# A change to a kernel

A Trainium2 kernel in raw Bass. Each change is traced through the code before it is run; then its result is given, and at the end why.

## The inputs

The reference program's inputs, by name, type and shape:

~~~text
L0_attn_hidden: float32 [16, 256, 128]
L0_attn_W_ctrl: float32 [128, 864]
L0_attn_b_ctrl: float32 [864]
L0_attn_W_block: float32 [64, 2, 2]
L0_attn_qconv_w: float32 [128, 4]
L0_attn_kconv_w: float32 [128, 4]
L0_attn_vconv_w: float32 [128, 4]
L0_attn_rms_m_w: float32 [8]
L0_attn_rms_v_w: float32 [128]
L0_attn_W_out: float32 [256, 128]
L0_attn_b_out: float32 [128]
L0_ffn_w_gate: float32 [352, 128]
L0_ffn_w_up: float32 [352, 128]
L0_ffn_w_down: float32 [128, 352]
~~~

## The kernel

This version passes the check below. Parts that the changes do not touch are left out, as marked.

~~~python
import concourse.bass as bass
from concourse import mybir
from contextlib import ExitStack
NB, NT, D = 16, 256, 128
NH, HD = 16, 8
# ... lines 6 to 11 stand in the diff
NG = NTOK // 128
QB = 16
HH = 8
LO = D // HH
NZ = 6
# ... lines 17 to 19 left out
def build(nc, hidden, wcols, bcols, conv_rows, conv_cols, wblk, wffn_gate, wffn_up, wffn_down,
# ... lines 21 to 23 left out
    MUL, ADD, SUB = ALU.mult, ALU.add, ALU.subtract
    with ExitStack() as ctx:
# ... lines 26 to 33 left out
        ident = sb("ident", [128, 128])
# ... lines 35 to 38 left out
        W_UG, W_ANG, W_CAND, W_Q, W_AB, W_OG = 0, 128, 256, 384, 768, 800
# ... lines 40 to 55 left out
        HID = [sb(f"HID{p}", [128, NG * F]) for p in range(2)]
        HM = sb("HM", [128, NG * F])
        wq_src = HID[1][:, 0:NWQ]
        PQ = sb("PQ", [128, 2, NM, 128])
# ... lines 60 to 68 left out
        XN = [sb(f"XN{p}", [128, NG, 128]) for p in range(2)]
# ... lines 70 to 72 left out
        XH, XM = sb("XH", [128, 512]), sb("XM", [128, 512])
# ... lines 74 to 76 left out
        h_s = sb("h_s", [128, 4, NG * F // QB])
        HQT = [sb(f"HQT{i}", [128, 3, 128]) for i in range(2)]
# ... lines 79 to 83 left out
        XNT = [sb(f"XNT{p}", [128, NB, CT]) for p in range(2)]
# ... lines 85 to 88 left out
        OC = sb("OC", [128, 2, NTOK])
        VSQ = V2
        LB = [sb(f"LB{p}", [128, LO, NZ, CT]) for p in range(2)]
        ABL = [sb(f"ABL{p}", [128, 4, CT]) for p in range(2)]
        SQ = sb("SQ", [128, LO, 2 * CT])
        ss, sr = sb("ss", [128, 2, 2 * CT]), sb("sr", [128, 2, 2 * CT])
        QK = [sb(f"QK{p}", [128, LO, 2, CT]) for p in range(2)]
        PR = sb("PR", [128, 2, LO, NM])
        CQ = sb("CQ", [128, 2, 2, NM])
        BC = [sb(f"BC{p}", [128, 2, 2, NM]) for p in range(2)]
        GA = [sb(f"GA{p}", [128, 2, NM]) for p in range(2)]
        A1B0 = sb("A1B0", [128, 2, NM])
        T1, T2 = sb("T1", [128, LO, NM]), sb("T2", [128, LO, NM])
        KH = [sb(f"KH{p}", [128, NM, 2, LO]) for p in range(2)]
        S = sb("S", [128, 2 * NM + 1, 2, HD, HD])
        MP = sb("MP", [128, 2, LO, HD])
        PD = sb("PD", [128, 2, 2, HD])
        DT = [sb(f"DT{p}", [128, NM, 2, LO]) for p in range(2)]
        OP = sb("OP", [128, 2, 128])
        OS = sb("OS", [128, 128])
        VP = sb("VP", [128, LO, 3])
        R = sb("R", [128, 2, NM, LO])
        TD = sb("TD", [128, NM, LO])
        RS = SQ[:, :, :].rearrange("q l t -> q (l t)")[:, 0:2 * NM * LO]
        rm, rq = sb("rm", [128, 64]), sb("rq", [128, 64])
        RO = [sb(f"RO{p}", [128, LO, CT]) for p in range(2)]
        VH = [sb(f"VH{p}", [128, HH, 3, CT]) for p in range(2)]
# ... lines 116 to 121 stand in the diff
            "wt_transposed", "wt_copied"))
        x_in, xr_in, z_st, ro_st, oc_in, out_st = (sem(n) for n in (
            "x_loaded", "residual_loaded", "z_stored", "reads_stored", "outs_loaded", "out_stored"))
# ... lines 125 to 131 stand in the diff
        block = ctx.enter_context(nc.Block())
        def num(ch):
            return 2 * ch[0] + ch[1]
        def move(ch, d):
            return ch[0] + (ch[1] + d) // 2, (ch[1] + d) % 2
        def past(value):
            return not isinstance(value, int) or value > 0
        def counts(eng, *values):
            return [x if isinstance(x, int) else eng.snap(eng.to_reg(x)) for x in values]
        def steps_of(eng, ch):
            start = num(ch) * CT if isinstance(ch[0], int) else (num(ch) * CT) % NT
            return bass.ds(start if isinstance(start, int) else eng.snap(eng.to_reg(start), min_val=0, max_val=NT - CT), CT)
        def run_chunks(eng, before, body, after):
# ... lines 145 to 147 left out
            with eng.Fori(1, NC // 2 - 1) as i:
                body((i, 0), None)
                body((i, 1), None)
            for c in (NC - 2, NC - 1):
                body((c // 2, c % 2), c)
            after()
        def has(c, d):
            return c is None or 0 <= c + d < NC
        def bcast(ap, axis, n):
            shape = list(ap.shape)
            shape.insert(axis, n)
            return ap.unsqueeze(axis).broadcast_to(shape)
# ... lines 160 to 162 left out
        def _(sp):
# ... lines 164 to 177 left out
            def store_rest(ch):
# ... lines 179 to 181 left out
                sp.wait_ge(s["f_evac"], n_f_evac)
                sp.wait_ge(s["rc_done"], n_rc_done)
# ... lines 184 to 189 left out
            def load_qkv(ch):
# ... lines 191 to 193 left out
                if past(n_state):
                    sp.wait_ge(s["state"], n_state)
                if past(n_vec):
                    sp.wait_ge(s["vec"], n_vec)
                if past(n_prepb):
                    sp.wait_ge(s["prepb"], n_prepb)
                sp.dma_start(LB[p][:, :, 0:3, :].rearrange("q l n t -> q l (n t)"),
                             zscr[p, 0].rearrange("b (h l) n t -> (b h) l (n t)", l=LO)).then_inc(lb_qkv[p], 16)
            def load_rest(ch):
# ... lines 203 to 205 left out
                sp.dma_start(LB[p][:, :, 3:6, :].rearrange("q l n t -> q l (n t)"),
                             zscr[p, 1].rearrange("b (h l) n t -> (b h) l (n t)", l=LO)).then_inc(lb_in[p], 16)
# ... lines 208 to 221 left out
            def relay_reads(ch):
                (k, p), c = ch, num(ch)
                n_reads, n_ro_st, n_fin_m = counts(sp, 6 * c + 6, 16 * c + 16, c)
                sp.wait_ge(s["reads"], n_reads)
# ... lines 226 to 253 left out
            def body(ch, c):
                nxt, nxt2, prv, prv2 = move(ch, 1), move(ch, 2), move(ch, -1), move(ch, -2)
# ... lines 256 to 273 left out
            def after():
                last = (NC // 2 - 1, 1)
# ... lines 276 to 281 left out
        def _(pool):
            g = nc.gpsimd
            def quant_scaled(src, xh, rs, blocks, semaphore, value):
                return g.tensor_tensor(xh.rearrange("q (n b) -> q n b", b=QB), src.rearrange("q (n b) -> q n b", b=QB),
                                       bcast(rs, 2, QB), MUL).then_inc(semaphore, 1)
            def quant_round(xh, xm, sc, dsem, dval, psem, base, n):
                pool.wait_ge(dsem, dval)
                g.tensor_tensor(xh, xh, xm, ADD).then_inc(psem, 1)
                pool.wait_ge(psem, base + 2)
                g.tensor_tensor(xh, xh, xm, SUB).then_inc(psem, 1)
# ... lines 292 to 298 left out
            def x_round(ch):
                c = num(ch)
                quant_round(XH[:, :], XM[:, :], None, s["qxd"], 6 * c + 6, s["qxp"], 4 * c, 512)
                g.tensor_tensor(XH[:, :].rearrange("q (n b) -> q n b", b=QB), XH[:, :].rearrange("q (n b) -> q n b", b=QB),
                                bcast(xq_s[:, 1, :], 2, QB), MUL).then_inc(s["qxp"], 1)
            def h_scaled(ch):
                c = num(ch)
                pool.wait_ge(s["qhd"], 6 * c + 4)
                quant_scaled(HID[ch[1]][:, :], HID[ch[1]][:, :], h_s[:, 3, :], 88, s["qhp"], 0)
            def h_round(ch):
                c = num(ch)
                quant_round(HID[ch[1]][:, :], HM[:, :], None, s["qhd"], 6 * c + 6, s["qhp"], 4 * c, NG * F)
                g.tensor_tensor(HID[ch[1]][:, :].rearrange("q (n b) -> q n b", b=QB), HID[ch[1]][:, :].rearrange("q (n b) -> q n b", b=QB),
                                bcast(h_s[:, 1, :], 2, QB), MUL).then_inc(s["qhp"], 1)
# ... lines 313 to 322 left out
            def prepb_norm(ch):
                c, p = num(ch), ch[1]
                base = 14 * c
                pool.wait_ge(s["ri_ready"], c + 1)
                if past(NM * (c - 1)):
                    pool.wait_ge(s["state"], NM * (c - 1))
                if past(6 * (c - 2) + 4):
                    pool.wait_ge(s["reads"], 6 * (c - 2) + 4)
                lb = LB[p][:, :, 0:2, :].rearrange("q (h i) n t -> q h i (n t)", i=HD)
                g.tensor_tensor(QK[p][:, :, :, :].rearrange("q (h i) n t -> q h i (n t)", i=HD), lb,
                                bcast(sr[:, :, :], 2, HD), MUL).then_inc(s["prepb"], 1)
                pool.wait_ge(s["prepb"], base + 1)
                if past(c):
                    pool.wait_ge(s["cq_ready"], c)
                qk = QK[p]
                g.tensor_tensor(PR[:, 0], odd(qk, 0, 1), even(qk, 0, 1), MUL).then_inc(s["prepb"], 1)
                g.tensor_tensor(PR[:, 1], even(qk, 0, 0), even(qk, 0, 1), MUL).then_inc(s["prepb"], 1)
            def prepb_pair(ch):
# ... lines 341 to 346 left out
                st = s["prepb"]
                g.tensor_tensor(GA[p][:, :, :], a0, a1, MUL).then_inc(st, 1)
                g.tensor_tensor(A1B0[:, :, :], a1, b0, MUL).then_inc(st, 1)
                pool.wait_ge(s["cq_ready"], c + 1)
                g.tensor_tensor(BC[p][:, :, :, :], CQ[:, :, :, :], bcast(b0, 1, 2), MUL).then_inc(st, 1)
# ... lines 352 to 354 left out
                kh = KH[p][:, :, :, :].rearrange("q m x (h i) -> q x h i m", i=HD)
                bc = BC[p][:, 0]
# ... lines 357 to 361 left out
                pool.wait_ge(st, base + 10)
                g.tensor_tensor(k1, k1, T1[:, :, :], SUB).then_inc(st, 1)
                g.tensor_tensor(heads(T2[:, :, :]), heads(v0), coef(bc), MUL).then_inc(st, 1)
                pool.wait_ge(st, base + 12)
                g.tensor_tensor(v1, v1, T2[:, :, :], SUB).then_inc(st, 1)
# ... lines 367 to 378 stand in the diff
                if past(2 * c):
                    pool.wait_ge(s["rd_red"], 2 * c)
                reads_times(ch, 1, 0, NM, NM * p + 1)
            def reads_even(ch):
# ... lines 383 to 391 stand in the diff
                if past(16 * c):
                    pool.wait_ge(ro_st, 16 * c)
                for x in range(2):
                    g.tensor_tensor(RO[p][:, :, x:CT:2].rearrange("q (h j) m -> q m h j", j=HD),
                                    R[:, x].rearrange("q m (h j) -> q m h j", j=HD),
                                    bcast(rq[:, x * 32:x * 32 + 32].rearrange("q (m h) -> q m h", h=2), 3, HD),
                                    MUL).then_inc(s["reads"], 1)
            def angle_rest(ch):
# ... lines 400 to 403 left out
                g.tensor_tensor(YA[:, :], YA[:, :], YN[:, :], SUB).then_inc(s["f_ready"], 1)
            def ret_cand(ch):
# ... lines 406 to 409 left out
                g.tensor_tensor(Z[:, 5, :], RET[:, :], CAND[:, :], MUL).then_inc(s["rc_done"], 1)
# ... lines 411 to 417 left out
            def finish(ch):
                (k, p), c = ch, num(ch)
                pool.wait_ge(s["sm"], c + 2)
# ... lines 421 to 424 left out
                g.tensor_tensor(SM[:, :], SM[:, :], XR[:, :, :].rearrange("q g d -> q (g d)"), ADD)\
                    .then_inc(s["out_ready"], 1)
            def before():
                g.memset(wq_src[:, 0:768], 0.0).then_inc(cst, 1)
                g.memset(ident[:, :], 0.0).then_inc(cst, 1)
# ... lines 430 to 434 left out
                g.memset(S[:, 2 * NM:2 * NM + 1], 0.0).then_inc(cst, 1)
# ... lines 436 to 438 left out
                for buffer, free in ((SM, out_st), (V2, s["sm"]), (XR[:, :, :].rearrange("q g d -> q (g d)"), s["out_ready"])):
                    g.memset(buffer[:, :], 0.0).then_inc(free, 64 if free is out_st else 1)
# ... lines 441 to 444 left out
                g.tensor_tensor(wq_h[:, :].rearrange("q (n b) -> q n b", b=QB), wq_src[:, :].rearrange("q (n b) -> q n b", b=QB),
                                bcast(wq_s[:, 3, :], 2, QB), MUL).then_inc(cact, 1)
                pool.wait_ge(cvd, 6)
                g.tensor_tensor(wq_h[:, :], wq_h[:, :], wq_m[:, :], ADD).then_inc(cact, 1)
                pool.wait_ge(cact, 2)
                g.tensor_tensor(wq_h[:, :], wq_h[:, :], wq_m[:, :], SUB).then_inc(cact, 1)
                pool.wait_ge(cact, 3)
                g.tensor_tensor(wq_src[:, :].rearrange("q (n b) -> q n b", b=QB), wq_h[:, :].rearrange("q (n b) -> q n b", b=QB),
                                bcast(wq_s[:, 1, :], 2, QB), MUL).then_inc(cact, 1)
# ... lines 454 to 457 left out
            def body(ch, c):
                nxt, nxt2, prv, prv2 = move(ch, 1), move(ch, 2), move(ch, -1), move(ch, -2)
                if c == 0:
                    angle_rest(nxt)
                if has(c, -1):
                    reads_odd(prv)
# ... lines 464 to 467 left out
                if has(c, -1):
                    h_round(prv)
                if has(c, -1):
                    reads_even(prv)
# ... lines 472 to 479 left out
                if has(c, -1):
                    reads_norm(prv)
                if has(c, 2):
                    ret_cand(nxt2)
# ... lines 484 to 493 stand in the diff
                finish(last)
            run_chunks(pool, before, body, after)
        @block.scalar
        def _(act):
# ... lines 498 to 509 left out
            def ln_normal(ch):
# ... lines 511 to 516 left out
                for t in range(NG):
                    a.activation(XN[p][:, t, :], X[:, t, :], ACT.Identity, bias=ln_sd[p][:, t, 2:3],
                                 scale=ln_sd[p][:, t, 1:2]).then_inc(s["xn_ready"], 1)
            def copy_xnt(ch):
# ... lines 521 to 524 left out
                a.activation(XNT[p][:, :, :], PJ[0][:, :].rearrange("q (b t) -> q b t", t=CT), ACT.Copy)\
# ... lines 526 to 539 left out
            def evac_cand(ch):
                c = num(ch)
                act.wait_ge(s["pj_done"], 10 * c + 3)
                if past(c):
                    act.wait_ge(s["rc_done"], c)
                a.activation(CAND[:, :], PJ[0][:, :], ACT.Silu, bias=b_all[:, 2:3]).then_inc(s["pj_evac"], 1)
# ... lines 546 to 552 left out
            def sine(ch):
# ... lines 554 to 557 left out
                a.activation(YA[:, :], YA[:, :], ACT.Sin, scale=6.283185).then_inc(s["sc_ready"], 1)
            def evac_gates(ch):
                (k, p), c = ch, num(ch)
                act.wait_ge(s["pj_done"], 10 * c + 7)
                if past(2 * c):
                    act.wait_ge(s["f_evac"], 2 * c)
                if past(c):
                    act.wait_ge(s["rc_done"], c)
                a.activation(UPD[:, :], PJ[0][:, :], ACT.Sigmoid, bias=b_all[:, 0:1])
                a.activation(RET[:, :], PJ[0][:, :], ACT.Sigmoid, bias=neg_bug[:, :], scale=-1.0).then_inc(s["pj_evac"], 1)
# ... lines 568 to 570 left out
                a.activation(AB[:, :], PJ[1][0:32, :], ACT.Sigmoid, bias=b_all[0:32, 6:7]).then_inc(s["pj_evac"], 1)
# ... lines 572 to 577 left out
            def squares(ch):
                (k, p), c = ch, num(ch)
                act.wait_ge(lb_qkv[p], 16 * k + 16)
                if past(c):
                    act.wait_ge(s["ss_ready"], c)
                if past(c - 2):
                    act.wait_ge(s["rms_sum"], c - 2)
                a.activation(SQ[:, :, :], LB[p][:, :, 0:2, :].rearrange("q l n t -> q l (n t)"), ACT.Square)\
                    .then_inc(s["sq_ready"], 1)
            def norms_sqrt(ch):
                c = num(ch)
                act.wait_ge(s["ss_ready"], c + 1)
                if past(14 * (c - 1) + 1):
                    act.wait_ge(s["prepb"], 14 * (c - 1) + 1)
                a.activation(sr[:, :, :], ss[:, :, :], ACT.Sqrt, bias=eps[:, 1:2]).then_inc(s["st_ready"], 1)
            def copy_xqt(ch):
# ... lines 594 to 597 left out
                a.activation(XQT[:, :], XT_B[:, :], ACT.Copy).then_inc(s["xqt"], 1)
# ... lines 599 to 604 left out
            def copy_ht(ch, t):
                c = num(ch)
                act.wait_ge(s["ht_tr"], NG * c + t + 1)
                if past(NG * c + t - 1):
                    act.wait_ge(s["dn"], NG * c + t - 1)
                a.activation(HQT[t % 2][:, 0:2, :], HT_B[:, 0:256].rearrange("q (n d) -> q n d", d=128), ACT.Copy)
                a.activation(HQT[t % 2][0:F - 256, 2, :], HT_B[0:F - 256, 256:384], ACT.Copy).then_inc(s["ht"], 1)
            def silu_down(ch):
                c = num(ch)
                act.wait_ge(s["dn"], NG * c + NG)
# ... lines 615 to 634 stand in the diff
                c = num(ch)
                act.wait_ge(s["rms_sum"], c + 1)
                if past(6 * c):
                    act.wait_ge(s["reads"], 6 * c)
                a.activation(rq[:, :], rm[:, :], ACT.Sqrt, bias=eps[:, 2:3]).then_inc(s["rms_sd"], 1)
            def vec_square(ch):
                (k, p), c = ch, num(ch)
                act.wait_ge(ov_in, 16 * c + 16)
                act.wait_ge(s["sm"], c + 1)
                a.activation(VSQ[:, :], OC[:, 1, :], ACT.Square, scale=D ** -0.5).then_inc(s["vsq"], 1)
            def vec_sqrt(ch):
                c = num(ch)
                act.wait_ge(s["fin_v"], c + 1)
                a.activation(v_s[:, 0, :], VV, ACT.Sqrt, bias=eps[:, 2:3]).then_inc(s["vsd"], 1)
            def vec_scale(ch):
                c = num(ch)
                act.wait_ge(s["vinv"], c + 1)
                act.wait_ge(s["sm"], c + 1)
                for t in range(NG):
                    ins = a.activation(V2[:, t * 128:(t + 1) * 128], V_B[:, t * 128:(t + 1) * 128], ACT.Copy,
                                       scale=v_s[:, 1, t:t + 1])
                ins.then_inc(s["v2"], 1)
# ... lines 657 to 663 left out
            def before():
# ... lines 665 to 691 left out
                for n in range(2):
                    act.wait_ge(wt_tr, n + 1)
                    a.activation(w_gu[:, n, :], (GATE_B, UP_B)[n][:, 0:F], ACT.Copy).then_inc(wt_ev, 1)
                act.wait_ge(wt_tr, 3)
                a.activation(w_dn[:, 0:2, :], XT_B[:, 0:256].rearrange("q (n d) -> q n d", d=128), ACT.Copy)
                a.activation(w_dn[0:F - 256, 2, :], XT_B[0:F - 256, 256:384], ACT.Copy).then_inc(wt_ev, 1)
            def body(ch, c):
                nxt, nxt2, prv, prv2 = move(ch, 1), move(ch, 2), move(ch, -1), move(ch, -2)
# ... lines 700 to 720 left out
                if has(c, -2):
                    vec_square(prv2)
                    vec_sqrt(prv2)
                    vec_scale(prv2)
# ... lines 725 to 732 left out
                if has(c, -1):
                    reads_square(prv)
# ... lines 735 to 737 left out
                if has(c, -1):
                    reads_sqrt(prv)
                if has(c, 2):
                    evac_gates(nxt2)
                if has(c, -1):
                    for t in range(NG):
                        copy_ht(prv, t)
                    silu_down(prv)
                if has(c, -2):
# ... lines 747 to 763 stand in the diff
                vec_scale(last)
                store_out(last)
                act.wait_ge(out_st, 64 * NC + 64)
            run_chunks(act, before, body, after)
        @block.vector
        def _(dve):
# ... lines 770 to 786 left out
            def quant_scale(src, q, ds, base):
                v.tensor_reduce(q[:, 0, :], src.rearrange("q (n b) -> q n b", b=QB), AX.X, ALU.max,
# ... lines 789 to 810 left out
            def h_scale(ch):
                c = num(ch)
                dve.wait_ge(s["hmul"], NG * c + NG)
                if past(4 * c):
                    dve.wait_ge(s["qhp"], 4 * c)
                quant_scale(HID[ch[1]][:, :], h_s, s["qhd"], 6 * c)
            def h_magic(ch):
# ... lines 818 to 832 stand in the diff
                if past(NG * (c - 1)):
                    dve.wait_ge(s["ht_tr"], NG * (c - 1))
                v.tensor_tensor(HID[ch[1]][:, t * F:(t + 1) * F], SG[t % 2][:, :], UP_B[:, 0:F], MUL).then_inc(s["hmul"], 1)
            def sumsq(ch):
                c = num(ch)
                dve.wait_ge(s["sq_ready"], c + 1)
                if past(c):
                    dve.wait_ge(s["st_ready"], c)
                v.tensor_reduce(ss[:, :, :], SQ[:, :, :].rearrange("q (h i) t -> q h t i", i=HD), AX.X, ADD)\
                    .then_inc(s["ss_ready"], 1)
            def inv_norms(ch):
                c = num(ch)
                dve.wait_ge(s["st_ready"], c + 1)
                v.reciprocal(sr[:, :, :], sr[:, :, :]).then_inc(s["ri_ready"], 1)
            def pair_dots(ch):
                c = num(ch)
                dve.wait_ge(s["prepb"], 14 * c + 3)
                if past(14 * (c - 1) + 6):
                    dve.wait_ge(s["prepb"], 14 * (c - 1) + 6)
                v.tensor_reduce(CQ[:, :, :, :].rearrange("q x h m -> q (x h) m"),
                                PR[:, :, :, :].rearrange("q x (h i) m -> q (x h) m i", i=HD), AX.X, ADD)\
                    .then_inc(s["cq_ready"], 1)
            def angle_round(ch):
# ... lines 856 to 859 left out
                v.tensor_scalar(YN[:, :], YA[:, :], ROUND_INT, ROUND_INT, ADD, SUB).then_inc(s["n_ready"], 1)
            def rotations(ch):
# ... lines 862 to 865 left out
                for f in range(2):
                    dve.wait_ge(s["pj_done"], 10 * c + 9 + f)
                    v.tensor_tensor(Z[:, 3 + f, :], PJ[f][:, :], UPD[:, :], MUL).then_inc(s["f_evac"], 1)
# ... lines 869 to 879 left out
            def vec_inv(ch):
                c = num(ch)
                dve.wait_ge(s["vsd"], c + 1)
                v.reciprocal(v_s[:, 1, :], v_s[:, 0, :]).then_inc(s["vinv"], 1)
            def final_sum(ch):
# ... lines 885 to 888 left out
                v.tensor_tensor(SM[:, :], M_B[:, :], V2[:, :], ADD).then_inc(s["sm"], 1)
            def vec_step(ch, t, part):
                (k, p), c = ch, num(ch)
                n = CT * c + t
                if part == 0:
# ... lines 894 to 896 left out
                    v.tensor_tensor(VP[:, :, :].rearrange("q (g e) f -> q g e f", e=2),
                                    LB[p][:, :, 3:6, t].rearrange("q (g e) f -> q g e f", e=2),
                                    bcast(prev, 2, 2), MUL).then_inc(s["vprod"], 1)
# ... lines 900 to 903 left out
            def pair_step(ch, m, fill):
# ... lines 905 to 907 left out
                slot = 2 * NM if (p == 0 and m == 0) else NM * p + m
                t0 = 2 * m
                if past(n):
                    dve.wait_ge(s["state"], n)
                state = bcast(S[:, slot].rearrange("q h i j -> q (h i) j"), 1, 2)
                v.tensor_tensor(MP[:, :, :, :], state, bcast(qk[:, :, 1, t0:t0 + 2].rearrange("q l t -> q t l"), 3, HD),
                                MUL).then_inc(s["prod"], 1)
                vec_step(ch, t0, 0)
                dve.wait_ge(s["prod"], n + 1)
                v.tensor_reduce(PD[:, :, :, :].rearrange("q x h j -> q (x h) j"),
                                MP[:, :, :, :].rearrange("q x (h i) j -> q (x h) j i", i=HD), AX.X, ADD)\
                    .then_inc(s["pred"], 1)
                vec_step(ch, t0, 1)
                dve.wait_ge(s["pred"], n + 1)
                v.tensor_tensor(DT[p][:, m, :, :], lb[:, :, 2, t0:t0 + 2].rearrange("q l t -> q t l"),
                                PD[:, :, :, :].rearrange("q x h j -> q x (h j)"), SUB).then_inc(s["delta"], 1)
                fill(m)
                dve.wait_ge(s["delta"], n + 1)
                v.tensor_tensor(OP[:, :, :].rearrange("q x (h i j) -> q (x h) i j", i=HD, j=HD),
                                bcast(KH[p][:, m, :, :].rearrange("q x (h i) -> q (x h) i", i=HD), 3, HD),
                                bcast(DT[p][:, m, :, :].rearrange("q x (h j) -> q (x h) j", j=HD), 2, HD), MUL)\
                    .then_inc(s["outer"], 1)
                vec_step(ch, t0 + 1, 0)
                dve.wait_ge(s["outer"], n + 1)
                v.tensor_tensor(OS[:, :], OP[:, 0, :], OP[:, 1, :], ADD).then_inc(s["osum"], 1)
                vec_step(ch, t0 + 1, 1)
                dve.wait_ge(s["osum"], n + 1)
                if m == NM - 1:
                    if past(7 * (c - 1) + 3):
                        dve.wait_ge(s["reads"], 6 * (c - 1) + 3)
                for hl in range(2):
                    ins = v.scalar_tensor_tensor(S[:, NM * p + m + 1, hl].rearrange("q i j -> q (i j)"),
                                                 S[:, slot, hl].rearrange("q i j -> q (i j)"), GA[p][:, hl, m:m + 1],
                                                 OS[:, hl * 64:(hl + 1) * 64], MUL, ADD)
                ins.then_inc(s["state"], 1)
            def before():
# ... lines 944 to 948 left out
                v.tensor_scalar(ang_bias[0:64, :], b_all[0:64, 1:2], 1.0 / TWO_PI, 0.25, MUL, ADD)
# ... lines 950 to 952 left out
                for n in range(QKV):
                    v.tensor_tensor(w_tap[:, n], bcast(w_all[:, W_Q + 128 * n:W_Q + 128 * n + 128], 1, TAPS), conv_row[:, n], MUL)
                v.tensor_copy(tap_sum[:, :, 3], conv_col[:, :, 3]).then_inc(cact_d, 1)
                for j in (2, 1, 0):
                    dve.wait_ge(cact_d, 3 - j)
                    v.tensor_tensor(tap_sum[:, :, j], tap_sum[:, :, j + 1], conv_col[:, :, j], ADD).then_inc(cact_d, 1)
                dve.wait_ge(cact_d, 4)
                v.tensor_tensor(conv_bias[:, :, :], tap_sum[:, :, :], bcast(b_all[:, 3:6], 2, TAPS), MUL)
                v.tensor_scalar(neg_bug[:, :], b_all[:, 0:1], -1.0, None, MUL)
                v.tensor_tensor(half[:, :], ident[:, 0:64], ident[:, 64:128], ADD).then_inc(cact_d, 1)
# ... lines 963 to 967 left out
                for n in range(2):
                    ins = v.tensor_scalar(w_os[:, n, :], w_o[:, n, :], rms_cols[:, n:n + 1], None, MUL)
                ins.then_inc(cv, 1)
# ... lines 971 to 976 left out
                dve.wait_ge(cact, 1)
                quant_magic(wq_h[:, :], wq_m[:, :], cvd, 0)
                angle_round((0, 0))
                rotations((0, 0))
                sumsq((0, 0))
# ... lines 982 to 990 stand in the diff
                        if m == 0:
                            angle_round(nxt)
                        if m == 3:
                            rotations(nxt)
                    if m == 0 and has(c, 2):
# ... lines 996 to 1004 left out
                        if m == 5:
                            angle_round(nxt2)
                        if m == 14:
                            rotations(nxt2)
# ... lines 1009 to 1036 stand in the diff
                for m in range(NM):
# ... lines 1038 to 1045 stand in the diff
                vec_inv(last)
                final_sum(last)
            run_chunks(dve, before, body, after)
        @block.tensor
        def _(pe):
            mm, tr = nc.tensor.matmul, nc.tensor.transpose
            def turn(c, u):
                if u < 2:
                    if past(2 * c - 1 + u):
                        pe.wait_ge(s["f_evac"], 2 * c - 1 + u)
# ... lines 1056 to 1059 left out
            def transpose_xn(ch):
# ... lines 1061 to 1063 left out
                for t in range(NG):
                    ins = tr(PJ[0][:, t * 128:(t + 1) * 128], XN[p][:, t, :], ident[:, :])
                ins.then_inc(s["pj_done"], 1)
            def project(ch, u, col, first=False):
# ... lines 1068 to 1071 left out
                if col < 0:
                    o = PJ[u % 2][:, :].rearrange("q (b t) -> q b t", t=CT)
                    mm(o, w_tap[:, u - 3, TAPS - 1, :], XNT[p][:, :, :], start=True, stop=False)
                    for j in range(TAPS - 1):
                        back, w = TAPS - 1 - j, w_tap[:, u - 3, j, :]
                        if not first:
                            mm(o[:, :, 0:back], w, XNT[1 - p][:, :, CT - back:], start=False, stop=False)
                        ins = mm(o[:, :, back:], w, XNT[p][:, :, 0:CT - back], start=False, stop=(j == TAPS - 2))
                else:
                    w = 32 if col == W_AB else 128
                    ins = mm(PJ[u % 2][0:w, :].rearrange("q (b t) -> q b t", t=CT), w_all[:, col:col + w],
                             XNT[p][:, :, :], start=True, stop=True)
                ins.then_inc(s["pj_done"], 1)
            def rotate(ch):
                c = num(ch)
                for f in range(2):
                    turn(c, 8 + f)
                    pe.wait_ge(s["sc_ready"], c + 1)
                    mm(PJ[f][:, :], w_rot[:, f].rearrange("q g e -> q (g e)"), YA[:, :], start=True, stop=True)\
                        .then_inc(s["pj_done"], 1)
            def transpose_xq(ch):
# ... lines 1093 to 1096 left out
                for t in range(NG):
                    ins = tr(XT_B[:, t * 128:(t + 1) * 128], XH[:, t * 128:(t + 1) * 128], ident[:, :])
                ins.then_inc(s["xq_tr"], 1)
            def reads_sum(ch, x):
                c = num(ch)
                if x == 0:
                    pe.wait_ge(s["xqt"], min(c + 2, NC) if isinstance(c, int) else c + 2)
                elif past(NG * c):
                    pe.wait_ge(s["ht"], NG * c)
                pe.wait_ge(s["reads"], 6 * c + (1 if x else 4))
                o = R_B[x]
                for i in range(HD):
                    pq = PQ[:, x].rearrange("q m (h i j) -> q m h i j", i=HD, j=HD)[:, :, :, i, :]
                    ins = mm(o.rearrange("q (m h j) -> q m h j", h=2, j=HD), ident[:, :], pq, start=(i == 0),
                             stop=(i == HD - 1 and x == 1))
# ... lines 1112 to 1117 stand in the diff
                if past(NG * c + t):
                    pe.wait_ge(s["sg"], NG * c + t)
                mm(GATE_B[:, 0:F], XQT[:, t * 128:(t + 1) * 128], w_gu[:, 0, :], start=True, stop=True)
                if past(NG * c + t):
                    pe.wait_ge(s["hmul"], NG * c + t)
                mm(UP_B[:, 0:F], XQT[:, t * 128:(t + 1) * 128], w_gu[:, 1, :], start=True, stop=True)\
                    .then_inc(s["gu"], 1)
            def down(ch, t):
                c = num(ch)
                if t == 0:
# ... lines 1128 to 1134 stand in the diff
                    if past(NG * c + t):
                        pe.wait_ge(s["ht"], NG * c + t)
                    for n in range(3):
                        w = min(128, F - 128 * n)
                        ins = tr(HT_B[0:w, n * 128:(n + 1) * 128], HID[ch[1]][:, t * F + 128 * n:t * F + 128 * n + w], ident[:, :])
                    ins.then_inc(s["ht_tr"], 1)
                if t > 0:
                    u = t - 1
                    pe.wait_ge(s["ht"], NG * c + u + 1)
                    for n in range(3):
                        w = min(128, F - 128 * n)
                        ins = mm(V_B[:, u * 128:(u + 1) * 128], HQT[u % 2][0:w, n, :], w_dn[0:w, n, :],
                                 start=(n == 0), stop=(n == 2))
                    ins.then_inc(s["dn"], 1)
            def out_gate(ch):
                c, p = num(ch), ch[1]
                if past(c - 1):
                    pe.wait_ge(s["sm"], c - 1)
                for t in range(NG):
                    o = M_B[:, t * 128:(t + 1) * 128]
                    mm(o, ones_row[:, :], bog_row[:, :], start=True, stop=False)
                    ins = mm(o, XNT[p][:, 4 * t:4 * t + 4, :].rearrange("q b t -> q (b t)"), w_all[:, W_OG:W_OG + 128], start=False, stop=True)
                ins.then_inc(s["og"], 1)
            def final_reads(ch):
                c = num(ch)
                pe.wait_ge(oc_in, 16 * c + 16)
                pe.wait_ge(s["gt"], min(c + 3, NC) if isinstance(c, int) else c + 3)
                for t in range(NG):
                    o = M_B[:, t * 128:(t + 1) * 128]
                    mm(o, ones_row[:, :], bout_row[:, :], start=True, stop=False)
                    ins = mm(o, OC[:, 0, t * 128:(t + 1) * 128], w_os[:, 0, :], start=False, stop=True)
                ins.then_inc(s["fin_m"], 1)
            def final_vec(ch):
# ... lines 1168 to 1174 stand in the diff
                for t in range(NG):
                    ins = mm(VV[:, t:t + 1], VSQ[:, t * 128:(t + 1) * 128], ones_col[:, :], start=True, stop=True)
                ins.then_inc(s["fin_v"], 1)
            def before():
                pe.wait_ge(cst, 12)
# ... lines 1180 to 1192 left out
                for n in range(2):
                    for t in range(3):
                        w = min(128, F - 128 * t)
                        ins = tr((GATE_B, UP_B)[n][:, 128 * t:128 * t + w],
                                 wq_src[0:w, (3 * n + t) * 128:(3 * n + t + 1) * 128], ident[0:w, 0:w])
                    ins.then_inc(wt_tr, 1)
                for t in range(3):
                    w = min(128, F - 128 * t)
                    ins = tr(XT_B[0:w, 128 * t:128 * t + 128], wq_src[:, 768 + 128 * t:768 + 128 * t + w], ident[:, :])
                ins.then_inc(wt_tr, 1)
            def body(ch, c):
                nxt, nxt2, prv, prv2 = move(ch, 1), move(ch, 2), move(ch, -1), move(ch, -2)
# ... lines 1205 to 1209 left out
                if has(c, -1):
                    reads_sum(prv, 1)
# ... lines 1212 to 1218 left out
                if has(c, -2):
                    final_reads(prv2)
                    final_vec(prv2)
                for t in range(1, NG):
# ... lines 1223 to 1225 left out
                    if t == 2 and has(c, -1):
                        reads_sum(prv, 0)
# ... lines 1228 to 1232 left out
                if has(c, -1):
                    down(prv, 0)
                    down(prv, 1)
                if has(c, 2):
                    rotate(nxt2)
# ... lines 1238 to 1252 stand in the diff
    import numpy as np
    import concourse.bacc as bacc
    from concourse.bass_utils import run_bass_kernel_spmd as run
    pre = "L0_attn_"
    x = np.ascontiguousarray(inputs[pre + "hidden"])
# ... lines 1258 to 1292 left out
~~~

## The check

Each version is built for the chip and then run in the instruction-level simulator with its race detector on. The run must end, and the outputs must be finite and agree with the reference within bounds. A version can fail by a data race, a semaphore race, a deadlock, NaN or inf, wrong values, a read of memory that it has not written, or a refusal by the build. The simulator fills memory that was never written with NaN and refuses most reads of bytes that still belong to an earlier tile. The race detector takes semaphore waits and drains, with what follows from them, as order. Queue order serves between TensorE's matmuls and transposes, except in the row-tile case below; on another engine it does not order a compute instruction's write after an earlier compute instruction's read, whatever the distance. It also counts as data races, when nothing orders them, two engines on one PSUM bank and 32-partition quadrant, reads included; two matmuls from different row tiles of one tiling mode into one bank and quadrant; and two Pool instructions in which different Q7 cores both read or both write the same 16 partitions, the cores being counted from each operand's start partition. A wait on an engine's compute instruction covers its earlier compute instructions. Most reads of SBUF or PSUM bytes last written under another tensor's name are refused, padding included.

## Change 1, to the kernel above

~~~diff
--- before.py
+++ after.py
@@ -6,6 +6,7 @@
 F = 352
 TAPS = 4
 CT = 32
+EARLY = 12
 NC = NT // CT
 NM = CT // 2
 NTOK = NB * CT
@@ -116,6 +117,7 @@
         PJ = [bank("PJ0"), bank("PJ1")]
         XT_B, GATE_B, UP_B, HT_B, M_B, V_B = (bank(n) for n in ("XT_B", "GATE_B", "UP_B", "HT_B", "M_B", "V_B"))
         R_B = [XT_B[:, 0:256], HT_B[:, 0:256]]
+        R_LAST = [PJ[0][:, 0:256], PJ[1][:, 0:256]]
         VV = HT_B[:, 400:400 + NG]
         w_in, wc_in, wf_in, cst, cv, cvd, cact, cact_d, wt_tr, wt_ev = (sem(n) for n in (
             "weights_loaded", "conv_weights_loaded", "ffn_weights_loaded", "consts_set", "weights_ready", "weights_scaled", "weights_rounded", "setup_steps",
@@ -125,7 +127,7 @@
         lb_qkv, lb_in = two("relaid_qkv_loaded"), two("relaid_rest_loaded")
         zq_st, vo_st, ov_in = sem("z_qkv_stored"), sem("vec_stored"), sem("vec_outs_loaded")
         names = ("ln_stats ln_aggr ln_std ln_rstd xn_ready pj_done pj_evac f_evac n_ready f_ready sc_ready "
-                 "rc_done sq_ready ss_ready st_ready ri_ready prepb cq_ready prod pred delta outer osum state gs "
+                 "rc_done sq_ready ss_ready st_ready ri_ready prepb cq_ready reads_early prod pred delta outer osum state gs "
                  "vprod vec reads rd_red r_odd rsq rms_sum rms_sd rms_inv vsq fin_m fin_v vsd vinv v2 sm outsum out_ready "
                  "qxd qxp xq_tr xqt gu sg hmul qhd qhp ht_tr ht dn gl gg og gt").split()
         s = {n: sem(n) for n in names}
@@ -367,12 +369,17 @@
                 g.tensor_tensor(heads(q0), heads(q0), coef(a0), MUL).then_inc(st, 1)
             def state_slot(p, m):
                 return 2 * NM if (p == 0 and m == 0) else NM * p + m
-            def reads_times(ch, x, m0, m1, slot):
+            def reads_times(ch, x, m0, m1, slot, done=s["reads"]):
                 p, n = ch[1], m1 - m0
                 q = (even if x == 0 else odd)(QK[p], 0, 0)
                 g.tensor_tensor(PQ[:, x, m0:m1, :].rearrange("q m (l j) -> q m l j", j=HD),
                                 S[:, slot:slot + n].rearrange("q m h i j -> q m (h i) j"),
-                                bcast(q[:, :, m0:m1].rearrange("q l m -> q m l"), 3, HD), MUL).then_inc(s["reads"], 1)
+                                bcast(q[:, :, m0:m1].rearrange("q l m -> q m l"), 3, HD), MUL).then_inc(done, 1)
+            def own_delta(ch, m0, m1, done, n):
+                p = ch[1]
+                g.tensor_tensor(TD[:, m0:m1, :].rearrange("q m (h j) -> q m h j", j=HD),
+                                DT[p][:, m0:m1, 0, :].rearrange("q m (h j) -> q m h j", j=HD),
+                                bcast(BC[p][:, 1, :, m0:m1].rearrange("q h m -> q m h"), 3, HD), MUL).then_inc(done, n)
             def reads_odd(ch):
                 c, p = num(ch), ch[1]
                 pool.wait_ge(s["state"], NM * c + NM)
@@ -383,9 +390,22 @@
                 c, p = num(ch), ch[1]
                 reads_times(ch, 0, 0, 1, state_slot(p, 0))
                 reads_times(ch, 0, 1, NM, NM * p + 1)
-                g.tensor_tensor(TD[:, :, :].rearrange("q m (h j) -> q m h j", j=HD),
-                                DT[p][:, :, 0, :].rearrange("q m (h j) -> q m h j", j=HD),
-                                bcast(BC[p][:, 1].rearrange("q h m -> q m h"), 3, HD), MUL).then_inc(s["reads"], 1)
+                own_delta(ch, 0, NM, s["reads"], 1)
+            def early_odd(ch):
+                c, p = num(ch), ch[1]
+                pool.wait_ge(s["state"], NM * c + EARLY)
+                pool.wait_ge(s["rd_red"], 2 * c)
+                reads_times(ch, 1, 0, EARLY, NM * p + 1, s["reads_early"])
+            def early_even(ch):
+                p = ch[1]
+                reads_times(ch, 0, 0, EARLY, NM * p, s["reads_early"])
+                own_delta(ch, 0, EARLY, s["reads_early"], 1)
+            def late_reads(ch):
+                c, p = num(ch), ch[1]
+                pool.wait_ge(s["state"], NM * c + NM)
+                reads_times(ch, 1, EARLY, NM, NM * p + 1 + EARLY)
+                reads_times(ch, 0, EARLY, NM, NM * p + EARLY)
+                own_delta(ch, EARLY, NM, s["reads"], 2)
             def reads_norm(ch):
                 (k, p), c = ch, num(ch)
                 pool.wait_ge(s["rms_inv"], c + 1)
@@ -484,10 +504,13 @@
                 h_scaled(ch)
                 if has(c, -1):
                     gates(prv)
+                if c == NC - 1:
+                    early_odd(ch)
+                    h_round(ch)
+                    early_even(ch)
             def after():
                 last = (NC // 2 - 1, 1)
-                reads_odd(last)
-                reads_even(last)
+                late_reads(last)
                 finish((NC // 2 - 1, 0))
                 reads_norm(last)
                 gates(last)
@@ -615,20 +638,20 @@
                 if past(c):
                     act.wait_ge(s["gg"], c)
                 a.activation(GL[:, :], V_B[:, :], ACT.Silu).then_inc(s["gl"], 1)
-            def reads_odd(ch):
+            def reads_odd(ch, banks=R_B):
                 c = num(ch)
                 act.wait_ge(s["rd_red"], 2 * c + 1)
                 if past(6 * c):
                     act.wait_ge(s["reads"], 6 * c)
-                a.activation(R[:, 1].rearrange("q m l -> q (m l)"), R_B[1], ACT.Copy).then_inc(s["r_odd"], 1)
-            def reads_square(ch):
+                a.activation(R[:, 1].rearrange("q m l -> q (m l)"), banks[1], ACT.Copy).then_inc(s["r_odd"], 1)
+            def reads_square(ch, banks=R_B):
                 c = num(ch)
                 act.wait_ge(s["rd_red"], 2 * c + 2)
                 if past(c):
                     act.wait_ge(s["rms_sum"], c)
                 act.wait_ge(s["ss_ready"], min(c + 3, NC) if isinstance(c, int) else c + 3)
-                a.activation(R[:, 0].rearrange("q m l -> q (m l)"), R_B[0], ACT.Copy)
-                a.activation(RS[:, 0:256], R_B[0], ACT.Square, scale=HD ** -0.5)
+                a.activation(R[:, 0].rearrange("q m l -> q (m l)"), banks[0], ACT.Copy)
+                a.activation(RS[:, 0:256], banks[0], ACT.Square, scale=HD ** -0.5)
                 a.activation(RS[:, 256:512], R[:, 1].rearrange("q m l -> q (m l)"), ACT.Square, scale=HD ** -0.5)\
                     .then_inc(s["rsq"], 1)
             def reads_sqrt(ch):
@@ -747,17 +770,18 @@
                     store_out(prv2)
                 if has(c, 1):
                     out_gate(nxt)
+                if c == NC - 1:
+                    vec_square(prv)
+                    vec_sqrt(prv)
+                    vec_scale(prv)
+                    for t in range(NG):
+                        copy_ht(ch, t)
+                    silu_down(ch)
             def after():
                 last, last2 = (NC // 2 - 1, 1), (NC // 2 - 1, 0)
-                reads_odd(last)
-                vec_square(last2)
-                vec_sqrt(last2)
-                vec_scale(last2)
-                reads_square(last)
+                reads_odd(last, R_LAST)
+                reads_square(last, R_LAST)
                 reads_sqrt(last)
-                for t in range(NG):
-                    copy_ht(last, t)
-                silu_down(last)
                 store_out(last2)
                 vec_square(last)
                 vec_sqrt(last)
@@ -818,15 +842,6 @@
                 c = num(ch)
                 dve.wait_ge(s["qhp"], 4 * c + 1)
                 quant_magic(HID[ch[1]][:, :], HM[:, :], s["qhd"], 6 * c)
-            def h_round(ch):
-                (k, p), c = ch, num(ch)
-                for n, (op, factor) in enumerate(((ADD, HM[:, :]), (SUB, HM[:, :]), (MUL, bcast(h_s[:, 1, :], 2, QB)))):
-                    dve.wait_ge(s["qhd"], 6 * c + 6)
-                    dve.wait_ge(s["qhp"], 4 * c + 1 + n)
-                    h = HID[p][:, :]
-                    if op is MUL:
-                        h = h.rearrange("q (n b) -> q n b", b=QB)
-                    v.tensor_tensor(h, h, factor, op).then_inc(s["qhp"], 1)
             def h_mul(ch, t):
                 c = num(ch)
                 dve.wait_ge(s["sg"], NG * c + t + 1)
@@ -982,9 +997,12 @@
                 inv_norms((0, 0))
                 pair_dots((0, 0))
             H_MUL = (6, 9, 10, 12)
+            H_MUL_LAST = (5, 7, 8, 9)
             def body(ch, c):
                 (k, p) = ch
                 nxt, nxt2, prv, prv2 = move(ch, 1), move(ch, 2), move(ch, -1), move(ch, -2)
+                end = c == NC - 1
+                h_muls = H_MUL_LAST if end else H_MUL
                 dve.wait_ge(lb_in[p], 32 * k + 32)
                 def fill(m):
                     if c == 0:
@@ -1009,28 +1027,30 @@
                     if m == 1:
                         x_magic(ch)
                     if has(c, -2):
-                        if m == 7:
+                        if m == (6 if end else 7):
                             vec_inv(prv2)
-                        if m == 8:
+                        if m == (7 if end else 8):
                             final_sum(prv2)
                     if has(c, 1):
                         if m == (4 if c == 0 else 3):
                             sumsq(nxt)
                         if m == (7 if c == 0 else 5):
                             inv_norms(nxt)
-                    if m in H_MUL:
-                        h_mul(ch, H_MUL.index(m))
+                    if m in h_muls:
+                        h_mul(ch, h_muls.index(m))
                     if m == 9 and has(c, 1):
                         pair_dots(nxt)
-                    if m == 13:
+                    if m == (10 if end else 13):
                         h_scale(ch)
                     if has(c, -1):
                         if m == 11:
                             reads_meansq(prv)
-                        if m == 13:
+                        if m == (12 if end else 13):
                             reads_inv(prv)
-                    if m == 15:
+                    if m == (13 if end else 15):
                         h_magic(ch)
+                    if end and m == 14:
+                        vec_inv(prv)
                 dve.wait_ge(s["prepb"], 14 * num(ch) + 14)
                 if past(16 * (num(ch) - 1)):
                     dve.wait_ge(vo_st, 16 * (num(ch) - 1))
@@ -1038,8 +1058,6 @@
                     pair_step(ch, m, fill)
             def after():
                 last, last2 = (NC // 2 - 1, 1), (NC // 2 - 1, 0)
-                h_round(last)
-                vec_inv(last2)
                 final_sum(last2)
                 reads_meansq(last)
                 reads_inv(last)
@@ -1112,6 +1130,22 @@
                 if x == 0:
                     ins = mm(o, ident[:, :], TD[:, :, :].rearrange("q m l -> q (m l)"), start=False, stop=True)
                 ins.then_inc(s["rd_red"], 1)
+            def reads_sum_last(ch, x, m0, m1):
+                c = num(ch)
+                if m0 == 0:
+                    pe.wait_ge(s["f_evac"], 2 * NC)
+                    pe.wait_ge(s["reads_early"], 1 if x else 3)
+                else:
+                    pe.wait_ge(s["reads"], 6 * c + (1 if x else 4))
+                o = R_LAST[x][:, m0 * LO:m1 * LO]
+                for i in range(HD):
+                    pq = PQ[:, x, m0:m1].rearrange("q m (h i j) -> q m h i j", i=HD, j=HD)[:, :, :, i, :]
+                    ins = mm(o.rearrange("q (m h j) -> q m h j", h=2, j=HD), ident[:, :], pq, start=(i == 0),
+                             stop=(i == HD - 1 and x == 1))
+                if x == 0:
+                    ins = mm(o, ident[:, :], TD[:, m0:m1, :].rearrange("q m l -> q (m l)"), start=False, stop=True)
+                if m1 == NM:
+                    ins.then_inc(s["rd_red"], 1)
             def gate_up(ch, t):
                 c = num(ch)
                 pe.wait_ge(s["xqt"], c + 1)
@@ -1128,7 +1162,7 @@
                     pe.wait_ge(s["qhp"], 4 * c + 4)
                     if past(c):
                         pe.wait_ge(s["vsd"], c)
-                    pe.wait_ge(s["r_odd"], c + 1)
+                    pe.wait_ge(s["r_odd"], min(c + 1, NC - 1) if isinstance(c, int) else c + 1)
                     if past(c):
                         pe.wait_ge(s["v2"], c)
                 if t < NG:
@@ -1168,7 +1202,7 @@
                 c = num(ch)
                 pe.wait_ge(s["gl"], c + 1)
                 pe.wait_ge(s["vsq"], c + 1)
-                pe.wait_ge(s["r_odd"], min(c + 2, NC) if isinstance(c, int) else c + 2)
+                pe.wait_ge(s["r_odd"], min(c + 2, NC - 1) if isinstance(c, int) else c + 2)
                 pe.wait_ge(s["ht"], NG * (c + 1))
                 for t in range(NG):
                     mm(V_B[:, t * 128:(t + 1) * 128], OC[:, 1, t * 128:(t + 1) * 128], w_os[:, 1, :], start=True, stop=True)
@@ -1238,15 +1272,20 @@
                 if has(c, -1):
                     for t in range(2, NG + 1):
                         down(prv, t)
+                if c == NC - 1:
+                    final_vec(prv)
+                    pe.wait_ge(s["sm"], NC - 1)
+                    final_reads(prv)
+                    reads_sum_last(ch, 1, 0, EARLY)
+                    for t in range(NG + 1):
+                        down(ch, t)
+                    reads_sum_last(ch, 0, 0, EARLY)
             def after():
                 last = (NC // 2 - 1, 1)
-                reads_sum(last, 1)
-                final_reads((NC // 2 - 1, 0))
-                final_vec((NC // 2 - 1, 0))
-                reads_sum(last, 0)
-                for t in range(NG + 1):
-                    down(last, t)
+                for x in (1, 0):
+                    reads_sum_last(last, x, EARLY, NM)
                 final_vec(last)
+                pe.wait_ge(s["sm"], NC)
                 final_reads(last)
             run_chunks(pe, before, body, after)
 def kernel(**inputs):
~~~

### Trace

1. Hunks in diff order.
- `EARLY = 12`; new views `R_LAST` = `PJ[0]`, `PJ[1]` columns 0:256; new semaphore `reads_early`.
- Pool: `reads_times` takes `done`; `own_delta` is split out; `early_odd`, `early_even`, `late_reads` are added. They touch PQ, TD, S, QK, DT, BC. Body of c = 7 gains early_odd, h_round(7), early_even.
- ACT: a `banks` argument; vec_* of chunk 6 and copy_ht/silu_down of chunk 7 move from `after` into body 7.
- DVE: h_round is removed; body 7 uses new slots; vec_inv(6) goes to m = 14.
- PE: `reads_sum_last`; r_odd caps become NC-1; final_vec(6), final_reads(6), down(7) move into body 7; `sm` waits are added.

2. Constants: NC = 8, NM = 16, LO = 16, NG = 4; the last chunk is c = 7, p = 1. Both `ch` and `c` are Python ints there, so `c == NC - 1` selects only that body.

3. Does `reads` still count six per chunk? Ordinary: odd 1, even 2, delta 1, norm 2. late_reads(7): odd 43, even 44, delta with +2 gives 46, norm 48. PE waits for 43 (x = 1) and 46 (x = 0), which match. `reads_early` goes 1, 2, 3; PE waits for 1 and 3. All increments come from Pool.

4. early_odd reads S slots 17..28, written by steps m = 0..11. `state >= 124` is 112 + 12, so all exist. early_even reads slots 16..27; slot 16 is chunk 6's last write. DVE's later steps write slots 29..32 and DT rows 12..15, disjoint from what is read. DT rows 0..11 precede those states.

5. Overwriting PQ and TD: their last readers are reads_sum(6, 1) and reads_sum(6, 0), which take `rd_red` to 13 and 14. early_odd waits for 14, and early_even follows that wait on Pool. late_reads writes rows 12..15 only, while PE's early matmuls read 0..11.

6. PSUM for the split sums. Early covers columns 0:192, late 192:256 of one bank. The late `start=True` clears the bank's has_written bits; the Trainium skill's PSUM page says only bits are cleared and unwritten bytes keep their data. The early group is complete by then: for x = 0 its TD matmul closes it, and x = 0 and x = 1 are in different banks. The early sums therefore survive.

7. Are the PJ banks free? Their last chunk's users are units 0..9 of chunk 7, run in body 5 as `nxt2`. The last readers are the rotations; `f_evac >= 16` is 2 per chunk times 8. ACT's evacuations of earlier units come before the rotate matmuls in unit order; `turn`'s remaining waits are left out.

8. `rd_red`: reads_sum_last increments only at `m1 == NM`, giving 15 then 16. ACT waits for 15 and 16. ACT reads PJ1 while PE writes PJ0, so banks differ.

9. Removed DVE h_round gave three `qhp` increments. Pool's h_round(7) gives ADD 30, SUB 31, MUL 32 after h_scaled 29; down(7, 0) waits for 32. Its `qhd >= 48` comes from h_magic at m = 13, which needs only qhp 29 from h_scaled, earlier on Pool.

10. Does Pool block DVE? early_odd needs state 124 (after m = 11) and h_round needs m = 13. DVE's m = 15 wait is `reads >= 39`, met by reads_even(6) earlier on Pool. No cycle.

11. The new DVE order puts h_mul 3 (m = 9) and h_scale (m = 10) before reads_meansq (m = 11). Could ACT hold the SiLU for h_mul 3 behind reads_sqrt(6), which waits for reads_meansq? Everything printed after reads_sqrt in the ACT body is evac_gates, copy_ht, silu_down, store_out, out_gate and, in body 7, vec_square, vec_sqrt, vec_scale. The gate SiLU must therefore precede reads_sqrt. reads_square in front needs only rd_red 14, rms_sum 6 and ss_ready 8, none from m ≥ 9 of this body.

12. vec_inv(6) at m = 14 waits for vsd 7, from ACT vec_sqrt(6), which waits for fin_v 7 from PE final_vec(6). That needs gl 7, vsq 7, r_odd min(8, 7) = 7 and ht 28. gl 7 follows copy_ht(6) and down(6). vsq 7 needs sm 7, set by final_sum(5) at m = 7 (sm is seeded with 1), and ov_in 112. The SP lines that load chunk 6's vector output are left out; nothing printed makes them wait for chunk 7's end.

13. final_reads(6) in body 7: oc_in 112 needs relay_reads(6), which waits for reads 42 (reads_norm(6), ahead of the new Pool block) and fin_m 6 (final_reads(5), earlier on PE). gt is capped at 8. The ACT line raising gt is left out; the printed place of `out_gate(nxt)` in body 6 fits 8 before body 7.

14. M_B: final_reads(6) overwrites what final_sum(5) reads; `sm >= 7` closes that. In `after`, `sm >= 8` guards final_sum(6), whose v2 7 and fin_m 7 are available before it.

15. V_B: final_vec(6) follows gl 7 (silu_down(6) read) and v2 6, waited for in down(6, 0). down(7, 0) waits for v2 7, so vec_scale(6) has read V_B. final_vec(7) waits for gl 8.

16. HT_B: down(7, 0) waits for vsd 7 (VV read), r_odd 7 (chunk 6's odd reads copied out) and ht 28. Chunk 7's sums no longer use HT_B, so r_odd 7 is enough; waiting for 8 here would deadlock, as reads_odd(7) now comes later on ACT. HQT[0] in copy_ht(7, 0) waits for dn 27, after its reader u = 2 of chunk 6.

17. V2/VSQ: vec_square(6) waits for sm 7 (final_sum(5) read V2); vec_scale(6) follows vinv 7, which follows fin_v 7, so VSQ is read. GL: silu_down(7) waits for gg 7 from gates(6), placed before early_odd on Pool.

18. Tail: final_vec(7) waits for vsq 8; vec_square(7) follows store_out(6), which depends on finish(6) and sm 8 from DVE's final_sum(6). late_reads precedes finish(6) and needs only state 128. reads_sqrt(7) needs reads_meansq(7), after final_sum(6). No cycle appears.

19. Weighing: no fault found. The riskiest access is the split accumulation in PJ; `f_evac` 16 and the bits-only clear close it. The remaining risk is the hidden SP order behind ov_in 112, ahead of vec_inv(6) at m = 14. A pass is forecast.

Verdict before the run: it passes the check (chance of passing: 77 in 100).

### Result

The version failed with a data race.

~~~text
RaceCondition: Single-core race (core 0)
READ(R) without proper synchronization with prior op WRITE(R) which is Activation instruction #407, but this READ is only synchronized with Activation instructions through #405.
Prior Instruction I-1983 : ACT Activation wait:S[reads]>=42 out=[dt.float32@R_set+256:[[512, 128], [1, 256]]] in=[dt.float32@PJ1_set:[[512, 128], [1, 256]], 0, 1, 0] func=ActivationFunctionType.Copy  update:S[r_odd]++1
Current Instruction I-1989 : ACT Activation out=[dt.float32@SQ_set+256:[[1024, 128], [1, 256]]] in=[dt.float32@R_set+256:[[512, 128], [1, 256]], 0, 0.3535533905932738, 0] func=ActivationFunctionType.Square  update:S[rsq]++1
~~~

## Trying a fix

The message pairs the ACT copy into `R[:, 1]` from PJ1, which is `reads_odd(last, R_LAST)` and raises `r_odd` to 8, with the ACT Square of `R[:, 1]` in `reads_square(last, R_LAST)`. The read is ordered only through Activation #405; the write is #407. Before the change PE's `final_vec` of chunk 6 waited for `r_odd` 8 ahead of `reads_sum(last, 0)`, so `rd_red` 16 brought the copy's completion back to ACT. The cap `min(c + 2, NC - 1)` lowers that wait to 7, and `reads_sum_last` waits for no `r_odd`, so `rd_red` 16 no longer implies the copy. A repair can make ACT see `r_odd` 8 before the Square. Restoring the cap NC would deadlock, since PE would wait inside body 7 for sums it issues later. A wait on ACT between the two calls suffices. In body 7, `final_vec(prv2)` still waits for 7, which covers chunk 6.

~~~diff
--- before.py
+++ after.py
@@ -781,4 +781,5 @@
                 last, last2 = (NC // 2 - 1, 1), (NC // 2 - 1, 0)
                 reads_odd(last, R_LAST)
+                act.wait_ge(s["r_odd"], NC)
                 reads_square(last, R_LAST)
                 reads_sqrt(last)
~~~

`r_odd` rises once per chunk, so NC = 8 is the value set by the copy just issued, and the wait cannot block on anything later. It orders the copy before the Square. No count changes, and PE's waits for 7 stay valid because the eighth increment follows the seventh on ACT. R's earlier Pool reader is covered by `reads` 42. What remains is a second lost order in the tail, where left-out lines of `reads_meansq`, `final_sum` and `store_out` matter. Chance of passing: 85 in 100.

The patched version passed the check.

The pass confirms that the race on `R[:, 1]` is gone and that the eighth `r_odd` causes neither deadlock nor semaphore race; the patched version was not run on a chip. The patch cures the fault and keeps the whole change. It orders slightly more than the race needs: the copy into `R[:, 0]` and the Square of `banks[0]`, which do not need `R[:, 1]`, also wait. The printed lines show no other place to mend.

## Why change 1 failed

The detector takes waits and drains, not ACT's queue order, as order between a write and a later read. Before the change three paths brought the copy back to ACT: `rd_red` 16, and `fin_v` 7 and `vinv` 7, for which `vec_sqrt(last2)` and `vec_scale(last2)` waited between the two calls. The first two followed PE's waits in `final_vec(last2)` for `r_odd` 8 and for `vsq` 7, which `vec_square(last2)` then raised after the copy. The third went through DVE, whose `vec_inv` waited for `vsd` 7, also raised after the copy. So the lower cap, which the try names, would not have opened the race alone: the `vec_*` calls had to move ahead of the copy as well.

Chip harm is unclear (not run). The Trainium skill's VectorE page reports stale same-engine reads, one ScalarE case included, but says of Vector ops that one intervening op removes them; here two ACTIVATEs intervene.

The trace in hindsight. No step asked who orders ACT's write of `R[:, 1]` before ACT's read of it. Step 8 went through `reads_odd` and `reads_square` but tested only `rd_red` and the banks: "ACT reads PJ1 while PE writes PJ0, so banks differ." It did not mention R.

Step 16 checked the cap from PE's side alone. "r_odd 7 is enough" holds for HT_B, and its deadlock remark is right, since `reads_odd(last, R_LAST)` follows `copy_ht(ch, t)` on ACT. Step 12 met the cap in `final_vec`, "r_odd min(8, 7) = 7", and did not ask what else the old wait for 8 had ordered. Step 19's "no fault found" is therefore wrong, and so is its claim that the remaining risk lay in the hidden SP order.

The diff showed it: three calls leave the space between `reads_odd` and `reads_square` in `after`, and after the caps no wait for `r_odd` 8 remains in the printed lines of the failing version. Listing the waits removed with the moved `vec_sqrt` would have led there. The recounted numbers of steps 3, 8 and 9 (`reads` 43, 46, 48; `rd_red` 15, 16; `qhp` 30 to 32) stand, and the patched version leaves them as they are.

To carry over. When calls are moved out from between a write and a read of one buffer on the same queue of an engine other than TensorE, or a wait on another engine is lowered, check whether a wait or a semaphore increment among them helped to bring that write's completion back; queue order alone does not count with this detector.
